# A change to a kernel

A Trainium2 kernel in raw Bass. Each change is traced through the code before it is run; then its result is given, and at the end why.

## The inputs

From the reference program:

~~~python
kernel_name = 'mk_gnn_preln_d2_gnn_r8_27dfb2'
~~~

The reference program's inputs, by name, type and shape:

~~~text
x: float32 [6250, 512]
src: int32 [100000]
dst: int32 [100000]
L0_gnn_W_src: float32 [512, 512]
L0_gnn_b_src: float32 [512]
L0_gnn_W_dst: float32 [512, 512]
L0_gnn_b_dst: float32 [512]
L0_gnn_W_val: float32 [512, 512]
L0_gnn_b_val: float32 [512]
L0_gnn_attn_l: float32 [8, 64]
L0_gnn_attn_r: float32 [8, 64]
L1_gnn_W1: float32 [512, 512]
L1_gnn_b1: float32 [512]
L1_gnn_W2: float32 [512, 512]
L1_gnn_b2: float32 [512]
~~~

## The kernel

This version passes the check below. Parts that the changes do not touch are left out, as marked.

~~~python
import numpy as np
import concourse.bass as bass
from concourse import mybir
from contextlib import ExitStack
F32 = mybir.dt.float32
BF16 = mybir.dt.bfloat16
F16 = mybir.dt.float16
I32 = mybir.dt.int32
ALU = mybir.AluOpType
ACT = mybir.ActivationFunctionType
AX = mybir.AxisListType
ds = bass.ds
P = 128
N, E, D, H = 6250, 100000, 512, 8
F = D // H
KC = D // P
TILES = -(-N // P)
NP = TILES * P
LAST = N - (TILES - 1) * P
J = -(-E // P)
EP = J * P
SLOTS = 8
BANKS = 4
HALF = D // 2 + H
AW = D + H
class Cut:
    def __init__(self, chunks):
        self.chunks = chunks
        self.edges = chunks * P
        self.groups = EP // self.edges
        self.slots = SLOTS // chunks
        unroll = 2 * self.slots
# ... lines 33 to 46 stand in the diff
HB = J // JB
EB = 13
EL_BATCHES = 18
# ... lines 50 to 54 left out
NA = -(-TILES // KT)
# ... lines 56 to 60 left out
class Step:
    def __init__(self, k, j, count, inner, turn=None):
        self.k, self.j, self.count, self.inner, self.turn = k, j, count, inner, turn
    def live(self, lag=0):
        return self.inner or 0 <= self.k - lag < self.count
    def past(self, n, lag=0):
        return self.inner or self.k - lag >= n
def pipelined(eng, count, unroll, lag, body, tail=0):
    lo = -(-(lag + unroll) // unroll) * unroll
# ... lines 70 to 79 stand in the diff
    with ctx:
        def sb(name, shape, dt=F32):
            return ctx.enter_context(nc.sbuf_tensor(name, shape, dt))
        def ps(name, shape):
            return ctx.enter_context(nc.psum_tensor(name, shape, F32))
        def sem(name):
            return ctx.enter_context(nc.semaphore(name))
        def dram(name, shape, dt=F32):
            return nc.dram_tensor(name, shape, dt, kind="Internal").ap()
        src_rows = dram("src_rows", [GROUPS, GE], I32)
        dst_rows = dram("dst_rows", [GROUPS, GE], I32)
# ... lines 91 to 96 stand in the diff
        h2_tab = dram("h2_tab", [NP, D])
        h3_tab = dram("h3_tab", [NP, D])
        big = sb("big", [P, TILES * AW])
        edge = sb("edge", [P, 2 * J * H])
        rows_w = sb("rows_w", [P, SLOTS, AW])
        wmat = sb("wmat", [P, KC, D + 2 * H])
# ... lines 103 to 112 left out
        gidx = [sb(f"gidx{c.chunks}", [P, c.blocks], I32) for c in (GAT, GCN)]
# ... lines 114 to 120 left out
        nmr = sb("nmr", [P, 2])
# ... lines 122 to 129 stand in the diff
        dinv = sb("dinv", [P, TILES])
# ... lines 131 to 133 left out
        el_idx = sb("el_idx", [P, 2, EB], I32)
        el_rows = sb("el_rows", [P, 2, EB * H])
# ... lines 136 to 141 stand in the diff
        tail_st = sb("tail_st", [P, 2, H])
        carry = sb("carry", [P, H])
        el = edge[:, 0:J * H].rearrange("p (j h) -> p j h", h=H)
# ... lines 145 to 150 stand in the diff
        dist = eler_hots[:, 4 * P:6 * P].rearrange("p (c n) -> p c n", c=2)
        stat = big[:, TILES * D:TILES * (D + 6)].rearrange("p (t s) -> p t s", s=6)
        ln = small[:, 0:4, :]
        iota_i = small[:, 4:7, :].rearrange("p s t -> p (s t)")[:, 0:P].bitcast(I32)
        W_src_sb = wmat[:, :, 0:D]
        rows = rows_w[:, :, 0:D]
# ... lines 157 to 162 stand in the diff
            def __call__(self, n):
                self.at += n
                assert self.at <= self.ap.shape[1]
                return self.ap[:, self.at - n:self.at]
# ... lines 167 to 174 stand in the diff
        step_of = flat_rows[:, 0:GCN.blocks * P].bitcast(I32)
# ... lines 176 to 180 left out
        part = Region(edge[:, J * H:2 * J * H])
# ... lines 182 to 189 left out
        part = Region(rows_w[:, 2:6, :].rearrange("p s n -> p (s n)"))
        b_f = part(2 * 2 * GE).rearrange("p (b s e) -> p b s e", b=2, s=2)
        part = Region(rows_w[:, 6:8, :].rearrange("p s n -> p (s n)"))
        hot_blk = part(JB * TILES).bitcast(BF16).rearrange("p (b j n) -> p b j n", b=2, j=JB)
        part = Region(rows_w[:, 2:6, :].rearrange("p s n -> p (s n)"))
# ... lines 195 to 197 left out
        part = Region(big[:, :])
# ... lines 199 to 204 left out
        halves = [slice(half * (J // 2), (half + 1) * (J // 2)) for half in range(2)]
        b_i = [part(c.blocks * 2 * c.edges).bitcast(I32).rearrange("p (b s e) -> p b s e", b=c.blocks, s=2)
               for c in (GAT, GCN)]
# ... lines 208 to 215 left out
        tr = [ps("tr0", [P, D]), ps("tr1", [P, D])]
        sm = [ps("sm0", [P, D]), ps("sm1", [P, D])]
        hist_ps = ps("hist_ps", [P, D])
# ... lines 219 to 224 stand in the diff
        borders_in, bval_in = sem("borders_in"), sem("bval_in")
        dve_setup, folded = sem("dve_setup"), sem("folded")
        x_in = [sem(f"x_in{c}") for c in range(TILES // XL + 1)]
        stat_set, ln_set, std_set, h_set, h_turned, hT_set, eler_set = map(sem, (
# ... lines 229 to 233 left out
        srcdst_in = [sem("srcdst_in0"), sem("srcdst_in1")]
        er_scattered, er_in, w_kept, el_idx_set, sc_idx_set = map(sem, (
            "er_scattered", "er_in", "w_kept", "el_idx_set", "sc_idx_set"))
        el_placed = sem("el_placed")
        w_in = [sem(f"w_in{k}") for k in range(GAT.blocks)]
        dve_prep, pe_prep, hot_set, hot_used, std_deg, er_idx_set, w_exp = map(sem, (
            "dve_prep", "pe_prep", "hot_set", "hot_used", "std_deg", "er_idx_set", "w_exp"))
        w_turned, w_placed, e_set, big_zeroed = map(sem, ("w_turned", "w_placed", "e_set", "big_zeroed"))
# ... lines 242 to 254 stand in the diff
        xr_in = [sem("xr_in0"), sem("xr_in1")]
        x1_kept = [sem("x1_kept0"), sem("x1_kept1")]
        mids = []
        for n in ("gcn1", "gcn2"):
            mids.append(dict(
                w_in=sem(f"{n}_w_in"), y_set=sem(f"{n}_y_set"), h_set=sem(f"{n}_h_set"), turned=sem(f"{n}_turned"),
                hT_set=sem(f"{n}_hT_set"), summed=sem(f"{n}_summed"), tab_set=sem(f"{n}_tab_set"),
                seeded=sem(f"{n}_seeded"), kept=[sem(f"{n}_kept0"), sem(f"{n}_kept1")]))
        b_in = [sem("b1_in"), sem("b2_in")]
        y_set, out_set = sem("y_set"), sem("out_set")
        x1_in = x_in + [sem(f"x1_in{n}") for n in range(len(x_in), OS)]
        x1_before = [16] * len(x_in) + [0] * (OS - len(x_in))
        x1_early_in, out_kept = sem("x1_early_in"), sem("out_kept")
        def slot_total(t, par, per=16):
            return (t - par) * (per // 2) + per
        def all_kept(eng, pair, per=16):
            eng.wait_ge(pair[0], per * ((TILES + 1) // 2))
            eng.wait_ge(pair[1], per * (TILES // 2))
        waits_passed = {eng: sem(f"waits_passed_{eng}") for eng in ("pool", "dve")}
        def wait_alone(name, eng, which, value):
            eng.wait_ge(which, value)
            eng.sem_inc(waits_passed[name], 1)
# ... lines 277 to 279 left out
        prep, pe_steps = [0], [0]
        marks = {}
        @block.vector
        def _(dve):
            def did(ins):
                prep[0] += 1
                ins.then_inc(dve_prep, 1)
                dve.wait_ge(dve_prep, prep[0])
            def issue(ins):
                prep[0] += 1
                ins.then_inc(dve_prep, 1)
# ... lines 291 to 299 left out
            for n, c in enumerate((GAT, GCN)):
# ... lines 301 to 303 left out
                counted, summed = first_i.bitcast(F32), last_i.bitcast(F32)
# ... lines 305 to 308 left out
                did(dve.tensor_copy(row[:, 1, 0:G], first_i))
                did(dve.tensor_copy(row[:, 0, 0:G], last_i))
# ... lines 311 to 316 stand in the diff
                marks[f"groups{n}"] = prep[0]
# ... lines 318 to 332 left out
            for n, c in enumerate((GAT, GCN)):
# ... lines 334 to 341 left out
                cols = stepcols[n][:, :, :]
# ... lines 343 to 348 stand in the diff
                marks[f"slots{n}"] = prep[0]
                turned()
                did(dve.memset(slot_i[n][0:1, 0:LAG], 0))
                for lo in range(0, c.blocks * P, D):
                    hi = min(lo + D, c.blocks * P)
# ... lines 354 to 441 left out
            def pick(s):
# ... lines 443 to 462 left out
                if s.live(3):
                    g, par = s.k - 3, (s.j - 3) % 2
                    dve.wait_ge(el_masked, g + 1)
                    dve.tensor_reduce(edge[:, ds(g * (Q * H) + J0 * H, Q * H)].rearrange("p (q h) -> p q h", h=H),
                                      picked[:, par, :, :, :].rearrange("p q a h -> p q h a"), AX.X, ALU.add).then_inc(el_picked, 1)
            pipelined(dve, PCOLS // Q, 4, 3, pick)
            dve.wait_ge(el_picked, PCOLS // Q)
            blocks = [(n, c, b) for n, c in enumerate((GAT, GCN)) for b in range(c.blocks)]
# ... lines 471 to 482 stand in the diff
                    to_turn(i + 1)
                n_w = min(P, c.steps - b * P)
# ... lines 485 to 491 stand in the diff
            dve.wait_ge(borders_in, 32)
# ... lines 493 to 557 left out
            for b in range(GAT.blocks):
                n_w = min(P, SP - b * P)
                for q in range(4):
                    i = 4 * b + q
                    dve.wait_ge(w_turned, i + 1)
# ... lines 563 to 602 stand in the diff
                    dve.wait_ge(m["turned"], t + 1)
                    if s.past(2, lag):
                        dve.wait_ge(m["summed"], t - 1)
                    dve.tensor_copy(rows[:, 4 + par, :], tr[par][:, :]).then_inc(m["hT_set"], 1)
# ... lines 607 to 613 left out
            def residual(s):
# ... lines 615 to 629 left out
                if s.live(3):
# ... lines 631 to 636 left out
                    dve.tensor_tensor(rstd[:, par:par + 1], small[:, 7, par:par + 1], dinv[:, ds(t, 1)],
                                      ALU.mult).then_inc(x1_rstd, 1)
                    dve.wait_ge(x1_rstd, 2 * t + 2)
                    dve.tensor_scalar(nmr[:, par:par + 1], mv[:, par, 0:1], rstd[:, par:par + 1], -1.0,
                                      ALU.mult, ALU.mult).then_inc(x1_nmr, 1)
# ... lines 642 to 648 stand in the diff
                if s.live():
                    t = s.k
                    dve.scalar_tensor_tensor(acc(t), acc(t), dinv[:, ds(t, 1)], bias[:, :],
                                             ALU.mult, ALU.add).then_inc(mids[1]["y_set"], 1)
# ... lines 653 to 659 stand in the diff
                if s.live():
                    t = s.k + base
                    dve.scalar_tensor_tensor(acc(t), acc(t), dinv[:, ds(t, 1)], bias[:, :],
                                             ALU.mult, ALU.add).then_inc(y_set, 1)
                if s.live(1):
                    t = s.k - 1 + base
                    dve.wait_ge(y_set, t + 1)
# ... lines 667 to 676 stand in the diff
            sp.dma_start(src_rows.rearrange("g e -> (g e)")[0:E].rearrange("(a n) -> a n", a=16),
                         src.rearrange("(a n) -> a n", a=16)).then_inc(edges_kept, 16)
# ... lines 679 to 705 left out
            for c in range(TILES // XL):
# ... lines 707 to 723 stand in the diff
            sp.wait_ge(dve_prep, marks["er_zero"])
            sp.dma_start(er_tab[0:EP, :].rearrange("(p j) h -> p (j h)", j=J),
                         er.rearrange("p j h -> p (j h)")).then_inc(er_zeroed, 16)
# ... lines 727 to 732 stand in the diff
                sp.dma_start(low_all[:, s.j, :], low_tab[ds(s.k * Q, Q), :].rearrange("q n -> (q n)").rearrange(
                    "(a n) -> a n", a=1).broadcast_to([P, Q * P])).then_inc(low_in[s.j], 16)
            pipelined(sp, PCOLS // Q, 4, 0, load_low)
# ... lines 736 to 747 stand in the diff
                    sp.wait_ge(m["tab_set"], t + 1)
                    sp.dma_start(tab[ds(t * P, P), :], rows[:, 6 + par, :]).then_inc(m["kept"][par], 16)
# ... lines 750 to 765 left out
            sp.dma_start(bias[:, :], on_all(b1)).then_inc(b_in[0], 16)
# ... lines 767 to 785 stand in the diff
                t = s.k
                sp.wait_ge(out_set, t + 1)
                sp.dma_start(out[ds(t * P, P), :], acc(t)).then_inc(out_kept, 16)
# ... lines 789 to 801 left out
        def _(pool):
# ... lines 803 to 821 left out
            pool.iota(step_of, pattern=[[1, GCN.blocks * P]], base=0, channel_multiplier=0).then_inc(step_of_set, 1)
            pool.wait_ge(h_set, TILES)
            for n, c in enumerate((GAT, GCN)):
# ... lines 825 to 830 stand in the diff
            pool.wait_ge(el_kept, 16)
            pool.wait_ge(edges_in, 16)
# ... lines 833 to 870 left out
            for b in range(GAT.blocks):
                if b >= 2:
# ... lines 873 to 897 stand in the diff
                    wait_alone("pool", pool, m["tab_set"], t + 1)
                    pool.tensor_tensor(acc(t), rows[:, 6 + par, :], rows[:, 6 + par, :], ALU.add).then_inc(m["seeded"], 1)
            def residual(s):
# ... lines 901 to 908 left out
                seed(mids[0], s, 5)
# ... lines 910 to 921 stand in the diff
# ... lines 922 to 948 left out
            def make_onehots(a):
                per = 2 // a["cut"].chunks
                def pair(s):
# ... lines 952 to 954 left out
                    for c in range(2):
                        act.activation(dist[:, c, :], iota[:, :], ACT.Abs,
                                       bias=a["ndrel"][:, ds(n * 2 + c, 1)]).then_inc(a["dist_set"], 1)
# ... lines 958 to 963 stand in the diff
                        half = s.j // WB
                        batch = s.turn * 2 + (half + 1)
# ... lines 966 to 1010 left out
        def _(pe):
# ... lines 1012 to 1075 left out
            def pick(s):
# ... lines 1077 to 1080 left out
                for q in range(Q):
                    for kt in range(KT):
                        for part in range(3):
                            last = pe.matmul(sum_ps[bank][:, q * NA * H:(q + 1) * NA * H],
                                             src_hot[:, par, kt, q * P:(q + 1) * P], el_parts[:, part, kt::KT, :],
                                             start=(kt == 0 and part == 0), stop=(kt == KT - 1 and part == 2))
                last.then_inc(el_summed, 1)
            pipelined(pe, PCOLS // Q, 4, 0, pick)
            i = 0
# ... lines 1090 to 1096 stand in the diff
                    last.then_inc(pe_prep, 1)
                    i += 1
            for n in range(3):
                pe.wait_ge(dve_prep, marks["ends"][n])
                for i in range(2):
                    last = pe.transpose(misc[0:H, i * P:(i + 1) * P], tail_st[:, i, :], ident[:, :])
# ... lines 1103 to 1106 left out
            for b in range(GAT.blocks):
                pe.wait_ge(w_in[b], 16)
                halves = w_rows[:, b % 2, :].rearrange("p (c e h) -> p c h e", c=2, h=H)
                for q in range(4):
# ... lines 1111 to 1113 left out
                    for n in range(4):
# ... lines 1115 to 1144 stand in the diff
                    if s.live(lag):
                        t, par = s.k - lag, (s.j - lag) % 2
                        pe.wait_ge(m["h_set"], t + 1)
                        if s.past(2, lag):
                            pe.wait_ge(m["hT_set"], t - 1)
                        turn(tr[par], 2 + par, m["turned"])
                    if s.live(lag + 1):
                        t, par = s.k - lag - 1, (s.j - lag - 1) % 2
                        pe.wait_ge(m["hT_set"], t + 1)
                        if s.past(2, lag + 1):
                            pe.wait_ge(m["tab_set"], t - 1)
# ... lines 1156 to 1164 stand in the diff
    import concourse.bacc as bacc
# ... lines 1166 to 1175 left out
~~~

## The check

Each version is built for the chip and then run in the instruction-level simulator with its race detector on. The run must end, and the outputs must be finite and agree with the reference within bounds. A version can fail by a data race, a semaphore race, a deadlock, NaN or inf, wrong values, a read of memory that it has not written, or a refusal by the build. The simulator fills memory that was never written with NaN and refuses most reads of bytes that still belong to an earlier tile. The race detector takes semaphore waits and drains, with what follows from them, as order. Queue order serves between TensorE's matmuls and transposes, except in the row-tile case below; on another engine it does not order a compute instruction's write after an earlier compute instruction's read, whatever the distance. It also counts as data races, when nothing orders them, two engines on one PSUM bank and 32-partition quadrant, reads included; two matmuls from different row tiles of one tiling mode into one bank and quadrant; and two Pool instructions in which different Q7 cores both read or both write the same 16 partitions, the cores being counted from each operand's start partition. A wait on an engine's compute instruction covers its earlier compute instructions. Most reads of SBUF or PSUM bytes last written under another tensor's name are refused, padding included.

## Change 1, to the kernel above

~~~diff
--- before.py
+++ after.py
@@ -33,14 +33,20 @@
         self.steps = -(-(self.groups + TILES - 1) // unroll) * unroll
         self.blocks = -(-self.steps // P)
 GAT, GCN = Cut(2), Cut(1)
+UNITS = J // 2
+RING = {2: 4, 1: 8}
 GE = GAT.edges
 GROUPS = GAT.groups
 SP = GAT.steps
 XL = 8
 OS = 8
-EARLY_X1 = 2 * J * H // D // XL * XL
-IDX = 16
+EARLY_X1 = 20
+IDX = 24
+PER_IDX = IDX // 2
+GPAD = -(-J // IDX) * IDX
 LAG = 2
+OFFS = 8
+MSGS = 3
 PAIRS = 3
 WB = 12
 JB = 17
@@ -70,10 +76,11 @@
     hi = lo + (count - tail - lo) // unroll * unroll
     for k in range(lo):
         body(Step(k, k % unroll, count, False, k // unroll))
-    with eng.Fori(0, (hi - lo) // unroll) as i:
-        for j in range(unroll):
-            body(Step(i * unroll + (lo + j), j, count, True, i + lo // unroll))
-    for k in range(hi, count + lag):
+    if hi > lo:
+        with eng.Fori(0, (hi - lo) // unroll) as i:
+            for j in range(unroll):
+                body(Step(i * unroll + (lo + j), j, count, True, i + lo // unroll))
+    for k in range(max(lo, hi), count + lag):
         body(Step(k, k % unroll, count, False, k // unroll))
 def build(nc, x, src, dst, W_src, b_src, W_dst, b_dst, W_val, b_val, attn_l, attn_r, W1, b1, W2, b2, out):
     ctx = ExitStack()
@@ -91,6 +98,9 @@
         el_tab = dram("el_tab", [NP, H])
         er_tab = dram("er_tab", [EP + NP, H])
         w_tab = dram("w_tab", [GROUPS, GE * H])
+        ends_tab = [dram(f"ends_tab{c.chunks}", [1, UNITS], I32) for c in (GAT, GCN)]
+        need_tab = [dram(f"need_tab{c.chunks}", [c.blocks, P], I32) for c in (GAT, GCN)]
+        slot_tab = [dram(f"slot_tab{c.chunks}", [c.blocks, P], I32) for c in (GAT, GCN)]
         low_tab = dram("low_tab", [PB * P, P], F16)
         v_tab = dram("v_tab", [NP, D])
         x1_tab = dram("x1_tab", [NP, D])
@@ -122,8 +132,11 @@
         epsc = sb("epsc", [P, 1])
         twoc = sb("twoc", [P, 1])
         eler_hots = sb("eler_hots", [P, TILES * 2 * H])
-        src_flat = sb("src_flat", [P, J], I32)
-        src_step = [sb(f"src_step{c.chunks}", [P, c.steps * c.chunks], I32) for c in (GAT, GCN)]
+        src_flat = sb("src_flat", [P, GCN.steps], I32)
+        need_i = [sb(f"need_i{c.chunks}", [P, c.blocks], I32) for c in (GAT, GCN)]
+        slotcol_i = [sb(f"slotcol_i{c.chunks}", [P, c.blocks], I32) for c in (GAT, GCN)]
+        ends_row = sb("ends_row", [1, UNITS + 1], I32)
+        src_group = sb("src_group", [P, GPAD], I32)
         ndrel = [sb(f"ndrel{c.chunks}", [P, c.steps * c.chunks]) for c in (GAT, GCN)]
         slot_i = [sb(f"slot_i{c.chunks}", [1, 8 + c.blocks * P], I32) for c in (GAT, GCN)]
         hist = sb("hist", [P, TILES])
@@ -136,6 +149,9 @@
         sc_rows = sb("sc_rows", [P, SB, H])
         sc_idx = sb("sc_idx", [P, SB], I32)
         row_idx = sb("row_idx", [P, 2, IDX], I32)
+        slot_row = [src_flat[0:1, 0:GAT.steps], src_flat[0:1, 0:GCN.steps]]
+        need_row = [src_flat[0:1, GAT.steps:GAT.steps + GAT.steps // 2],
+                    ndrel[0][0:1, 0:GCN.steps // 2].bitcast(I32)]
         edgecols_i = sb("edgecols_i", [P, 2], I32)
         edgecols = sb("edgecols", [P, 2])
         stepcols = [sb(f"stepcols{c.chunks}", [P, 6, c.blocks]) for c in (GAT, GCN)]
@@ -145,6 +161,9 @@
         top = edge[:, J * H:2 * J * H].rearrange("p (j h) -> p j h", h=H)
         w_step = edge[:, 0:SP * 2 * H].rearrange("p (w q) -> p w q", q=2 * H)
         w_rows = edge[:, SP * 2 * H:SP * 2 * H + 2 * GE * H].rearrange("p (b n) -> p b n", b=2)
+        msgs = edge[:, SP * 2 * H:SP * 2 * H + MSGS * 2 * AW].rearrange("p (m c n) -> p m c n", m=MSGS, n=AW)
+        gcn_ring = edge[:, 0:2 * RING[1] * D].rearrange("p (s n) -> p s n", n=D)
+        early_x1 = edge[:, 2 * RING[1] * D:2 * RING[1] * D + 8 * D].rearrange("p (s n) -> p s n", n=D)
         rden = edge[:, SP * 2 * H + 2 * GE * H:SP * 2 * H + 2 * GE * H + TILES * H].rearrange("p (t h) -> p t h", h=H)
         eler = eler_hots[:, :].rearrange("p (t q) -> p t q", q=2 * H)
         onehot = eler_hots[:, 0:4 * P].rearrange("p (b c n) -> p b c n", b=2, c=2)
@@ -157,6 +176,8 @@
         W_dst_sb = rows[:, 0:KC, :]
         attn_sb = rows[:, KC:KC + 2, :]
         bsd_sb = rows[:, KC + 2:KC + 4, :]
+        def x1_early(t):
+            return early_x1[:, t, :] if t < 8 else rows[:, t - 8, :] if t < 16 else wmat[:, t - 16, 0:D]
         class Region:
             def __init__(self, ap):
                 self.ap, self.at = ap, 0
@@ -167,8 +188,8 @@
         part = Region(edge[:, :])
         fold = part(KC * D).rearrange("p (k n) -> p k n", k=KC)
         bfold = part(2 * D).rearrange("p (s n) -> p s n", s=2)
-        g_i = [[src_step[1][0:1, 0:GAT.groups], src_step[1][0:1, GAT.groups:2 * GAT.groups]],
-               [src_step[0][0:1, 0:GCN.groups], ndrel[0][0:1, 0:GCN.groups].bitcast(I32)]]
+        g_i = [[src_group[0:1, 0:GAT.groups], src_group[0:1, GAT.groups:2 * GAT.groups]],
+               [ndrel[1][0:1, 0:GCN.groups].bitcast(I32), ndrel[0][0:1, 0:GCN.groups].bitcast(I32)]]
         g_row = [part(2 * c.blocks * P)[0:1, :].rearrange("p (s g) -> p s g", s=2) for c in (GAT, GCN)]
         assert part.at <= J * H
         flat_rows = rows_w[:, :, :].rearrange("p s n -> p (s n)")
@@ -219,6 +240,7 @@
         misc = ps("misc", [P, D])
         sum_ps, half_ps = mm + tr, sm + [hist_ps, misc]
         w_ps = [bank[:, 0:WB * 2 * H].rearrange("p (w q) -> p w q", q=2 * H) for bank in (sum_ps[3], half_ps[3])]
+        ends_kept, tabs_kept, tabs_in, chunks_in = map(sem, ("ends_kept", "tabs_kept", "tabs_in", "chunks_in"))
         pad_set, const_set, ident_set, edges_kept, fold_in, edges_in, dst_in = map(sem, (
             "pad_set", "const_set", "ident_set", "edges_kept", "fold_in", "edges_in", "dst_in"))
         firsts_in = [sem("firsts_in0"), sem("firsts_in1")]
@@ -242,13 +264,21 @@
         low_kept, src_hot_set, el_summed, a_hot_set, el_masked, el_picked = map(sem, (
             "low_kept", "src_hot_set", "el_summed", "a_hot_set", "el_masked", "el_picked"))
         low_in = [sem(f"low_in{b}") for b in range(4)]
+        gcn_rows_in = [sem(f"gcn_rows_in{u}") for u in range(RING[1])]
+        gat_rows_in = [sem(f"gat_rows_in{u}") for u in range(RING[2])]
+        w_col_set = sem("w_col_set")
+        idx_in = [sem("idx_in0"), sem("idx_in1")]
+        batches = [len(range(b * PER_IDX, UNITS, 2 * PER_IDX)) for b in range(2)]
         agg = []
-        for n, c in (("gat", 0), ("gcn1", 1), ("gcn2", 1)):
+        for n, (name, c) in enumerate((("gat", 0), ("gcn1", 1), ("gcn2", 1))):
+            units = RING[(GAT, GCN)[c].chunks]
             agg.append(dict(
-                cut=(GAT, GCN)[c], src=src_step[c], ndrel=ndrel[c], slot=slot_i[c],
-                rows_in=[sem(f"{n}_rows_in{u}") for u in range((GAT, GCN)[c].slots)],
-                idx_set=sem(f"{n}_idx_set"), dist_set=sem(f"{n}_dist_set"), onehot_set=sem(f"{n}_onehot_set"),
-                msg_set=sem(f"{n}_msg_set"), step_sum=sem(f"{n}_step_sum"), acc_added=sem(f"{n}_acc_added")))
+                cut=(GAT, GCN)[c], ndrel=ndrel[c], slot=slot_i[c], units=units, freed=1 + c,
+                rows_in=(gat_rows_in, gcn_rows_in)[c], idx_before=[16 * n * batches[b] for b in range(2)],
+                rows_before=[32 * (n == 2) * len(range(u, UNITS, units)) for u in range(units)],
+                rows_ready=sem(f"{name}_rows_ready"), slot_free=sem(f"{name}_slot_free"),
+                dist_set=sem(f"{name}_dist_set"), onehot_set=sem(f"{name}_onehot_set"),
+                msg_set=sem(f"{name}_msg_set"), step_sum=sem(f"{name}_step_sum"), acc_added=sem(f"{name}_acc_added")))
         xb_set, w_ps_set = sem("xb_set"), sem("w_ps_set")
         rden_set, xr_scaled, x1_set, x1_stat, x1_var, x1_std, x1_rstd, x1_nmr = map(sem, (
             "rden_set", "xr_scaled", "x1_set", "x1_stat", "x1_var", "x1_std", "x1_rstd", "x1_nmr"))
@@ -311,6 +341,8 @@
                 did(dve.scalar_tensor_tensor(counted, row[:, 0, 0:G], 1.0, row[:, 1, 0:G], ALU.add, ALU.subtract))
                 did(dve.tensor_tensor_scan(summed, ones[0:1, 0:1].to_broadcast([1, G]), counted, 0.0, ALU.mult, ALU.add))
                 did(dve.tensor_tensor(row[:, 0, 0:G], summed, counted, ALU.subtract))
+                did(dve.tensor_copy(first_i, summed))
+                marks[f"ends{n}"] = prep[0]
                 did(dve.tensor_tensor(summed, row[:, 1, 0:G], row[:, 0, 0:G], ALU.subtract))
                 did(dve.tensor_copy(row[:, 1, 0:1], summed[:, 0:1]))
                 did(dve.tensor_tensor(row[:, 1, 1:G], summed[:, 1:G], summed[:, 0:G - 1], ALU.subtract))
@@ -343,6 +375,14 @@
                 did(dve.tensor_copy(cols[:, 0:2, :], sm[1][:, 0:2 * c.blocks].rearrange("p (b v) -> p v b", v=2)))
                 did(dve.tensor_scalar(gidx[n][:, :], cols[:, 0, :], -1.0, None, ALU.add))
                 marks[f"gidx{n}"] = prep[0]
+                if n == 0:
+                    did(dve.tensor_copy(need_i[n][:, :], cols[:, 0, :]))
+                else:
+                    did(dve.tensor_scalar(need_i[n][:, :], gidx[n][:, :], 1, None, ALU.arith_shift_right))
+                    did(dve.tensor_scalar(need_i[n][:, :], need_i[n][:, :], 1.0, None, ALU.add))
+                did(dve.tensor_scalar(slotcol_i[n][:, :], gidx[n][:, :], (RING[2], 2 * RING[1])[n] - 1, None, ALU.bitwise_and))
+                did(dve.tensor_scalar(slotcol_i[n][:, :], slotcol_i[n][:, :], float((2 * AW, D)[n]), None, ALU.mult))
+                marks[f"slotcol{n}"] = prep[0]
                 did(dve.tensor_tensor(cols[:, 4, :], cols[:, 1, :], stepf[:, 0:c.blocks], ALU.add))
                 did(dve.tensor_scalar(tile0[n][:, :], cols[:, 4, :], float(P), None, ALU.mult))
                 did(dve.tensor_scalar(cols[:, 5, :], cols[:, 4, :], float(TILES - 1), float(AW), ALU.min, ALU.mult))
@@ -471,12 +511,17 @@
             def to_turn(i):
                 n, c, b = blocks[i]
                 if b == 0:
-                    dve.wait_ge(srcdst_in[n], 16 * 2 * c.blocks)
+                    if n == 1:
+                        dve.wait_ge(chunks_in, 32)
+                    dve.wait_ge(srcdst_in[n], 16 * c.blocks)
                 half = b_f[:, i % 2, :, 0:c.edges]
-                issue(dve.tensor_copy(half[:, 0, :], b_i[n][:, b, 0, :]))
+                if n == 1:
+                    issue(dve.tensor_copy(half[:, 0, :], b_i[n][:, b, 0, :]))
                 issue(dve.tensor_scalar(half[:, 1, :], b_i[n][:, b, 1, :], tile0[n][:, b:b + 1], -1.0,
                                         ALU.subtract, ALU.mult))
                 marks[f"block{i}"] = prep[0]
+            dve.wait_ge(ends_kept, 32)
+            issue(dve.memset(src_group[:, GCN.groups:GPAD], 0))
             to_turn(0)
             for i, (n, c, b) in enumerate(blocks):
                 if i + 1 < len(blocks):
@@ -485,7 +530,9 @@
                 turned()
                 got = tr[i % 2][:, 0:2 * c.edges].rearrange("p (s c w) -> p s w c", s=2, c=c.chunks)
                 at = slice(b * P * c.chunks, (b * P + n_w) * c.chunks)
-                issue(dve.tensor_copy(src_step[n][:, at].rearrange("p (w c) -> p w c", c=c.chunks), got[:, 0, 0:n_w, :]))
+                if n == 1:
+                    n_g = min(P, c.groups - b * P)
+                    issue(dve.tensor_copy(src_group[:, b * P:b * P + n_g], tr[i % 2][:, 0:n_g]))
                 issue(dve.tensor_copy(ndrel[n][:, at].rearrange("p (w c) -> p w c", c=c.chunks), got[:, 1, 0:n_w, :]))
             settle()
             marks["tables"] = prep[0]
@@ -563,40 +610,58 @@
                     dve.tensor_copy(w_step[:, b * P:b * P + n_w, 4 * q:4 * q + 4],
                                     tr[i % 2][:, :].rearrange("p (q w) -> p w q", q=4)[:, 0:n_w, :]).then_inc(w_placed, 1)
             dve.wait_ge(w_placed, 4 * GAT.blocks)
-            def aggregate(a, weighted):
-                per = 2 if weighted else 1
-                c, offs = a["cut"], [None]
-                banks = PAIRS if weighted else BANKS
+            def load_offs(a, k):
+                return nc.values_load_multi_w_load_instructions(
+                    a["slot"][0:1, ds(k, OFFS)], engines=(mybir.EngineType.DVE,), min_val=0,
+                    max_val=(TILES - 1) * AW, skip_runtime_bounds_check_because="clamped when the table is made")[1]
+            def aggregate_weighted(a):
+                offs, need, slot = [None], [None], [None]
                 def step(s):
-                    if weighted and s.live():
-                        w, u = s.k, s.j % c.slots
-                        dve.wait_ge(a["rows_in"][u], (w - u) * 8 + 32)
-                        view = rows[:, 2 * u:2 * u + 2, :].rearrange("p c (h f) -> p c h f", f=F)
+                    if s.j % OFFS == 0:
+                        if s.live():
+                            _, need[0] = nc.values_load_multi_w_load_instructions(
+                                need_row[0][:, ds(s.turn * WB + s.j // 2, OFFS // 2)],
+                                engines=(mybir.EngineType.DVE,), min_val=1, max_val=UNITS)
+                            _, slot[0] = nc.values_load_multi_w_load_instructions(
+                                slot_row[0][:, ds(s.k, OFFS)], engines=(mybir.EngineType.DVE,), min_val=0,
+                                max_val=(RING[2] - 1) * 2 * AW, skip_runtime_bounds_check_because="masked when the table is made")
+                        offs[0] = load_offs(a, s.k)
+                    if s.live():
                         weights = w_ps[s.j // WB][:, s.j % WB, :].rearrange("p (c h) -> p c h", c=2)
                         if s.j % WB == 0:
                             dve.wait_ge(w_ps_set, s.turn * 2 + (s.j // WB + 1))
-                        dve.tensor_tensor(view, view, weights.unsqueeze(3).to_broadcast([P, 2, H, F]),
-                                          ALU.mult).then_inc(a["msg_set"], 1)
-                        dve.tensor_copy(rows_w[:, 2 * u:2 * u + 2, D:AW], weights).then_inc(a["msg_set"], 1)
-                    if s.j % BANKS == 0:
-                        _, offs[0] = nc.values_load_multi_w_load_instructions(
-                            a["slot"][0:1, ds(s.k, BANKS)], engines=(mybir.EngineType.DVE,), min_val=0,
-                            max_val=(TILES - 1) * AW, skip_runtime_bounds_check_because="clamped when the table is made")
+                        if s.j % 2 == 0:
+                            dve.wait_ge(a["rows_ready"], need[0][s.j % OFFS // 2])
+                        got = flat_rows[:, ds(slot[0][s.j % OFFS], 2 * AW)].rearrange("p (c n) -> p c n", c=2)
+                        dve.tensor_tensor(msgs[:, s.j % MSGS, :, 0:D].rearrange("p c (h f) -> p c h f", f=F),
+                                          got[:, :, 0:D].rearrange("p c (h f) -> p c h f", f=F),
+                                          weights.unsqueeze(3).to_broadcast([P, 2, H, F]), ALU.mult).then_inc(a["msg_set"], 1)
                     if s.live(LAG):
-                        w, bank = s.k - LAG, (s.j - LAG) % banks
+                        w, bank = s.k - LAG, (s.j - LAG) % PAIRS
                         dve.wait_ge(a["step_sum"], w + 1)
                         if s.past(1, LAG):
-                            dve.wait_ge(a["acc_added"], per * w)
-                        o = offs[0][s.j % BANKS]
-                        if weighted:
-                            for half, bank_ps in enumerate((sum_ps[bank], half_ps[bank])):
-                                part = big[:, ds(o + half * (AW // 2), AW // 2)]
-                                dve.tensor_tensor(part, part, bank_ps[:, 0:AW // 2], ALU.add).then_inc(a["acc_added"], 1)
-                        else:
-                            dve.tensor_tensor(big[:, ds(o, D)], big[:, ds(o, D)], sum_ps[bank][:, :], ALU.add).then_inc(a["acc_added"], 1)
-                pipelined(dve, c.steps, 2 * WB if weighted else 2 * BANKS, LAG, step)
+                            dve.wait_ge(a["acc_added"], 2 * w)
+                        o = offs[0][s.j % OFFS]
+                        for half, bank_ps in enumerate((sum_ps[bank], half_ps[bank])):
+                            part = big[:, ds(o + half * (AW // 2), AW // 2)]
+                            dve.tensor_tensor(part, part, bank_ps[:, 0:AW // 2], ALU.add).then_inc(a["acc_added"], 1)
+                pipelined(dve, SP, 2 * WB, LAG, step)
+            def aggregate(a):
+                offs = [None]
+                def step(s):
+                    if s.j % OFFS == 0:
+                        offs[0] = load_offs(a, s.k)
+                    if s.live(LAG):
+                        w, bank = s.k - LAG, (s.j - LAG) % BANKS
+                        dve.wait_ge(a["step_sum"], w + 1)
+                        if s.past(1, LAG):
+                            dve.wait_ge(a["acc_added"], w)
+                        o = offs[0][s.j % OFFS]
+                        dve.tensor_tensor(big[:, ds(o, D)], big[:, ds(o, D)], sum_ps[bank][:, :], ALU.add).then_inc(a["acc_added"], 1)
+                pipelined(dve, a["cut"].steps, OFFS, LAG, step)
+            dve.wait_ge(tabs_in, 48)
             dve.wait_ge(big_zeroed, 1)
-            aggregate(agg[0], True)
+            aggregate_weighted(agg[0])
             def bank_out(m, s, lag):
                 if s.live(lag):
                     t, par = s.k - lag, (s.j - lag) % 2
@@ -642,7 +707,7 @@
                 bank_out(mids[0], s, 4)
             pipelined(dve, TILES, 2, 4, residual)
             dve.wait_ge(mids[0]["seeded"], TILES)
-            aggregate(agg[1], False)
+            aggregate(agg[1])
             dve.wait_ge(b_in[0], 16)
             dve.wait_ge(agg[1]["acc_added"], GCN.steps)
             def between(s):
@@ -653,7 +718,7 @@
                 bank_out(mids[1], s, 2)
             pipelined(dve, TILES, 2, 2, between)
             dve.wait_ge(mids[1]["seeded"], TILES)
-            aggregate(agg[2], False)
+            aggregate(agg[2])
             dve.wait_ge(b_in[1], 16)
             dve.wait_ge(agg[2]["acc_added"], GCN.steps)
             def finish(s, base, x1):
@@ -667,10 +732,10 @@
                     dve.scalar_tensor_tensor(acc(t), acc(t), 0.0, x1(s.k - 1, (s.j - 1) % OS),
                                              ALU.max, ALU.add).then_inc(out_set, 1)
             dve.wait_ge(x1_early_in, 16 * EARLY_X1)
-            pipelined(dve, EARLY_X1, OS, 1, lambda s: finish(s, 0, lambda k, slot: edge[:, ds(k * D, D)]))
+            pipelined(dve, EARLY_X1, OS, 1, lambda s: finish(s, 0, lambda k, slot: x1_early(k)))
             def loaded(k, slot):
                 dve.wait_ge(x1_in[slot], (k - slot) * (16 // OS) + (16 + x1_before[slot]))
-                return rows[:, slot, :]
+                return gcn_ring[:, slot, :]
             pipelined(dve, TILES - EARLY_X1, OS, 1, lambda s: finish(s, EARLY_X1, loaded))
         @block.sync
         def _(sp):
@@ -707,17 +772,31 @@
                 sp.dma_start(big[:, c * XL * D:(c + 1) * XL * D].rearrange("p (t d) -> p t d", d=D),
                              x[c * XL * P:(c + 1) * XL * P, :].rearrange("(t p) d -> p t d", p=P)).then_inc(x_in[c], 16)
             sp.dma_start(first(TILES - 1)[0:LAST, :], x[(TILES - 1) * P:N, :]).then_inc(x_in[TILES // XL], 16)
-            sp.dma_start(src_flat[:, :], src_rows.rearrange("g e -> (g e)").rearrange("(p j) -> p j", j=J)).then_inc(edges_in, 16)
+            sp.dma_start(src_flat[:, 0:J], src_rows.rearrange("g e -> (g e)").rearrange("(p j) -> p j", j=J)).then_inc(edges_in, 16)
             sp.wait_ge(folded, 10)
             sp.dma_start(wmat[:, :, 0:D], W_val.rearrange("(k p) n -> p k n", p=P)).then_inc(wval_in, 16)
             with nc.allow_non_contiguous_dma(reason="single dst at the borders of partitions"):
                 sp.dma_start(edgecols_i[1:P, 0:1], dst_flat[0:P - 1, J - 1:J]).then_inc(borders_in, 16)
                 sp.dma_start(edgecols_i[0:P - 1, 1:2], dst_flat[1:P, 0:1]).then_inc(borders_in, 16)
+                for n in range(2):
+                    sp.wait_ge(dve_prep, marks[f"ends{n}"])
+                    ends = g_i[n][0] if n == 0 else g_i[n][0].rearrange("a (u two) -> a u two", two=2)[:, :, 1]
+                    sp.dma_start(ends_tab[n], ends).then_inc(ends_kept, 16)
+                for n in range(2):
+                    sp.wait_ge(dve_prep, marks[f"slotcol{n}"])
+                    sp.dma_start(need_tab[n].rearrange("b p -> p b"), need_i[n][:, :]).then_inc(tabs_kept, 16)
+                    sp.dma_start(slot_tab[n].rearrange("b p -> p b"), slotcol_i[n][:, :]).then_inc(tabs_kept, 16)
             def keep_v(s):
                 t, par = s.k, s.j
                 sp.wait_ge(v_set, 2 * t + 2)
                 sp.dma_start(v_tab[ds(t * P, P), :], rows[:, par, :]).then_inc(v_kept[par], 16)
             pipelined(sp, TILES, 2, 0, keep_v)
+            sp.wait_ge(h_set, TILES)
+            src_chunks = src_rows.rearrange("g (c e) -> (g c) e", e=P)
+            whole = GCN.groups // P
+            sp.dma_start(b_i[1][:, 0:whole, 0, :], src_chunks[0:whole * P, :].rearrange(
+                "(b p) e -> p b e", p=P)).then_inc(chunks_in, 16)
+            sp.dma_start(b_i[1][0:GCN.groups - whole * P, whole, 0, :], src_chunks[whole * P:, :]).then_inc(chunks_in, 16)
             sp.wait_ge(eler_set, TILES)
             sp.dma_start(el_tab.rearrange("(t p) h -> p t h", p=P), eler[:, :, 0:H]).then_inc(el_kept, 16)
             sp.dma_start(wmat[:, :, 0:D], W1.rearrange("(k p) n -> p k n", p=P)).then_inc(mids[0]["w_in"], 16)
@@ -727,6 +806,37 @@
             sp.wait_ge(dve_prep, marks["low_T"])
             sp.dma_start(low_tab.rearrange("(b r) n -> r b n", r=P), low_T[:, :, :]).then_inc(low_kept, 16)
             sp.wait_ge(low_kept, 16)
+            def load_tabs(n):
+                steps = (GAT, GCN)[n].steps
+                sp.wait_ge(ends_kept, 32)
+                sp.wait_ge(tabs_kept, 64)
+                sp.dma_start(ends_row[:, 0:UNITS], ends_tab[n]).then_inc(tabs_in, 16)
+                sp.dma_start(slot_row[n], slot_tab[n].rearrange("b p -> (b p)")[0:steps].rearrange(
+                    "(a n) -> a n", a=1)).then_inc(tabs_in, 16)
+                with nc.allow_non_contiguous_dma(reason="the count of every second step"):
+                    sp.dma_start(need_row[n], need_tab[n].rearrange("b p -> (b p)")[0:steps].rearrange(
+                        "(a n two) -> a n two", a=1, two=2)[:, :, 1]).then_inc(tabs_in, 16)
+            def load_idx(at, b):
+                sp.dma_start(row_idx[:, b, :], src_group[:, ds(at, IDX)]).then_inc(idx_in[b], 16)
+            def relay(a, done):
+                units, freed, free = a["units"], a["freed"], [None]
+                def step(s):
+                    g, u = s.k, s.j % units
+                    sp.wait_ge(a["rows_in"][u], (g - u) * (32 // units) + (32 + a["rows_before"][u]))
+                    sp.sem_inc(a["rows_ready"], 1)
+                    if s.j % PER_IDX == 0 and (s.inner or g + PER_IDX < UNITS):
+                        load_idx((s.turn * 2 + (s.j // PER_IDX + 1)) * IDX, (s.j // PER_IDX + 1) % 2)
+                    if s.j % 4 == 0:
+                        lo = freed if not s.inner and g == 0 else 0
+                        n = 4 if s.inner else min(4, UNITS - g)
+                        _, ends = nc.values_load_multi_w_load_instructions(
+                            ends_row[:, ds(g + lo - freed, n - lo)], engines=(mybir.EngineType.SP,), min_val=1,
+                            max_val=a["cut"].steps)
+                        free[0] = (None,) * lo + tuple(ends)
+                    if s.past(freed):
+                        sp.wait_ge(done, free[0][s.j % 4])
+                        sp.sem_inc(a["slot_free"], 1)
+                pipelined(sp, UNITS, 2 * PER_IDX, 0, step)
             def load_low(s):
                 if s.past(4):
                     sp.wait_ge(src_hot_set, (s.k - 3) * KT)
@@ -736,12 +846,18 @@
             sp.wait_ge(er_scattered, 16 * TILES)
             sp.dma_start(er.rearrange("p j h -> p (j h)"),
                          er_tab[0:EP, :].rearrange("(p j) h -> p (j h)", j=J)).then_inc(er_in, 16)
+            sp.wait_ge(dve_prep, marks["tables"])
+            load_idx(0, 0)
+            sp.wait_ge(el_placed, EL_BATCHES)
+            load_tabs(0)
             by_part = w_tab.rearrange("g n -> (g n)").rearrange("(p n) -> p n", p=P)
             for half, at in enumerate(halves):
                 at = slice(at.start * H, at.stop * H)
                 sp.wait_ge(w_exp, half + 1)
                 sp.dma_start(by_part[:, at], edge[:, at]).then_inc(w_kept, 16)
+            relay(agg[0], agg[0]["msg_set"])
             sp.wait_ge(rden_set, 2)
+            load_tabs(1)
             def keep_table(m, tab, s, lag):
                 if s.live(lag):
                     t, par = s.k - lag, (s.j - lag) % 2
@@ -767,19 +883,25 @@
             sp.wait_ge(mids[0]["summed"], TILES)
             sp.dma_start(wmat[:, :, 0:D], W2.rearrange("(k p) n -> p k n", p=P)).then_inc(mids[1]["w_in"], 16)
             all_kept(sp, x1_kept)
-            def fetch_early(s):
-                sp.wait_ge(agg[1]["acc_added"], s.k * 32 + 32)
-                sp.dma_start(edge[:, ds(s.k * D, D)], x1_tab[ds(s.k * P, P), :]).then_inc(x1_early_in, 16)
-            assert 32 * EARLY_X1 <= GCN.steps
-            pipelined(sp, EARLY_X1, 2, 0, fetch_early)
+            sp.wait_ge(tabs_in, 96)
+            load_idx(0, 0)
+            relay(agg[1], agg[1]["step_sum"])
+            for t in range(8):
+                sp.dma_start(x1_early(t), x1_tab[t * P:(t + 1) * P, :]).then_inc(x1_early_in, 16)
             def between(s):
                 keep_table(mids[1], h3_tab, s, 0)
             pipelined(sp, TILES, 2, 0, between)
             sp.wait_ge(mids[1]["y_set"], TILES)
             sp.dma_start(bias[:, :], on_all(b2)).then_inc(b_in[1], 16)
+            load_idx(0, 0)
+            all_kept(sp, mids[1]["kept"])
+            sp.wait_ge(mids[1]["seeded"], TILES)
+            for t in range(8, EARLY_X1):
+                sp.dma_start(x1_early(t), x1_tab[t * P:(t + 1) * P, :]).then_inc(x1_early_in, 16)
+            relay(agg[2], agg[2]["step_sum"])
             sp.wait_ge(agg[2]["acc_added"], GCN.steps)
             def load_x1(k, slot):
-                sp.dma_start(rows[:, slot, :], x1_tab[ds((k + EARLY_X1) * P, P), :]).then_inc(x1_in[slot], 16)
+                sp.dma_start(gcn_ring[:, slot, :], x1_tab[ds((k + EARLY_X1) * P, P), :]).then_inc(x1_in[slot], 16)
             for slot in range(OS):
                 load_x1(slot, slot)
             def keep_early(s):
@@ -825,6 +947,8 @@
                 pool.wait_ge(dve_prep, marks[f"gidx{n}"])
                 for b in range(c.blocks):
                     for s, tab in enumerate((src_rows, dst_rows)):
+                        if s == 0:
+                            continue
                         by_group = tab if c.chunks == 2 else tab.rearrange("g (c e) -> (g c) e", e=c.edges)
                         pool.indirect_dma_start(b_i[n][:, b, s, :], None, by_group,
                                                 bass.IndirectOffsetOnAxis(ap=gidx[n][:, b:b + 1], axis=0)).then_inc(srcdst_in[n], 16)
@@ -873,25 +997,22 @@
                     pool.wait_ge(w_turned, 4 * (b - 1))
                 pool.indirect_dma_start(w_rows[:, b % 2, :], None, w_tab,
                                         bass.IndirectOffsetOnAxis(ap=gidx[0][:, b:b + 1], axis=0)).then_inc(w_in[b], 16)
-            def gather(tab, a):
-                c = a["cut"]
-                per = IDX // c.chunks
+            def gather(tab, a, ring):
                 def step(s):
-                    w, u, b = s.k, s.j % c.slots, s.j // per
-                    if s.past(c.slots):
-                        wait_alone("pool", pool, a["step_sum"], w - c.slots + 1)
-                    if s.j % per == 0:
-                        pool.tensor_copy(row_idx[:, b, :], a["src"][:, ds(w * c.chunks, IDX)]).then_inc(a["idx_set"], 1)
-                        wait_alone("pool", pool, a["idx_set"], s.turn * 2 + (b + 1))
-                    for i in range(c.chunks):
-                        slot, n = u * c.chunks + i, (s.j % per) * c.chunks + i
+                    g, u, b = s.k, s.j % a["units"], s.j // PER_IDX
+                    if s.past(a["units"]):
+                        wait_alone("pool", pool, a["slot_free"], g - a["units"] + 1)
+                    if s.j % PER_IDX == 0:
+                        wait_alone("pool", pool, idx_in[b], s.turn * 16 + (16 + a["idx_before"][b]))
+                    for i in range(2):
+                        n = s.j % PER_IDX * 2 + i
                         pool.indirect_dma_start(
-                            rows[:, slot, :], None, tab,
+                            ring[:, 2 * u + i, :], None, tab,
                             bass.IndirectOffsetOnAxis(ap=row_idx[:, b, n:n + 1], axis=0)).then_inc(a["rows_in"][u], 16)
-                pipelined(pool, c.steps, 2 * per, 0, step)
+                pipelined(pool, UNITS, 2 * PER_IDX, 0, step)
             pool.wait_ge(dve_prep, marks["tables"])
             all_kept(pool, v_kept)
-            gather(v_tab, agg[0])
+            gather(v_tab, agg[0], rows)
             def seed(m, s, lag):
                 if s.live(lag):
                     t, par = s.k - lag, (s.j - lag) % 2
@@ -910,12 +1031,14 @@
             pipelined(pool, TILES, 2, 5, residual)
             all_kept(pool, mids[0]["kept"])
             all_kept(pool, x1_kept)
-            gather(h2_tab, agg[1])
+            pool.wait_ge(mids[0]["seeded"], TILES)
+            gather(h2_tab, agg[1], gcn_ring)
             def between(s):
                 seed(mids[1], s, 3)
             pipelined(pool, TILES, 2, 3, between)
             all_kept(pool, mids[1]["kept"])
-            gather(h3_tab, agg[2])
+            pool.wait_ge(mids[1]["seeded"], TILES)
+            gather(h3_tab, agg[2], gcn_ring)
         @block.scalar
         def _(act):
             act.wait_ge(const_set, 9)
@@ -958,6 +1081,9 @@
                     act.wait_ge(a["dist_set"], 2 * n + 2)
                     if s.past(2):
                         act.wait_ge(a["step_sum"], per * (n - 1))
+                    if per == 1:
+                        act.activation(msgs[:, s.j % MSGS, :, D:AW], w_step[:, ds(n, 1), :].rearrange("p w (c h) -> p (w c) h", c=2),
+                                       ACT.Copy).then_inc(w_col_set, 1)
                     act.activation(onehot[:, s.j % 2, :, :], dist[:, :, :], ACT.Relu,
                                    bias=ones[:, 0:1], scale=-1.0).then_inc(a["onehot_set"], 1)
                     if per == 1 and s.j % WB == 2:
@@ -1090,7 +1216,7 @@
             for c in (GAT, GCN):
                 for b in range(c.blocks):
                     pe.wait_ge(dve_prep, marks[f"block{i}"])
-                    for s in range(2):
+                    for s in range(1 if c.chunks == 2 else 0, 2):
                         for h in range(c.chunks):
                             last = pe.transpose(tr[i % 2][:, (c.chunks * s + h) * P:(c.chunks * s + h + 1) * P],
                                                 b_f[:, i % 2, s, h * P:(h + 1) * P], ident[:, :])
@@ -1115,30 +1241,41 @@
                         c, h = divmod(4 * q + n, H)
                         last = pe.transpose(tr[i % 2][:, n * P:(n + 1) * P], halves[:, c, h, :], ident[:, :])
                     last.then_inc(w_turned, 1)
-            def aggregate(a, weighted):
-                c = a["cut"]
-                per, banks = (2, PAIRS) if weighted else (1, BANKS)
+            def aggregate_weighted(a):
                 def step(s):
-                    w, u, bank = s.k, s.j % c.slots, s.j % banks
-                    if weighted:
-                        pe.wait_ge(a["onehot_set"], w + 1)
-                        pe.wait_ge(a["msg_set"], 2 * w + 2)
-                        hots = [onehot[:, s.j % 2, n, :] for n in range(2)]
-                    else:
-                        pe.wait_ge(a["onehot_set"], s.turn * (c.slots // 2) + (s.j // 2 + 1))
-                        pe.wait_ge(a["rows_in"][u], (w - u) * 2 + 16)
-                        hots = [onehot[:, s.j // 2 % 2, s.j % 2, :]]
-                    if s.past(banks):
-                        pe.wait_ge(a["acc_added"], per * (w - banks + 1))
-                    halves = ((sum_ps[bank], 0, AW // 2), (half_ps[bank], AW // 2, AW)) if weighted else ((sum_ps[bank], 0, D),)
-                    for n, hot in enumerate(hots):
-                        for bank_ps, lo, hi in halves:
-                            last = pe.matmul(bank_ps[:, 0:hi - lo], hot, rows_w[:, c.chunks * u + n, lo:hi],
-                                             start=(n == 0), stop=(n == c.chunks - 1))
+                    w, bank = s.k, s.j % PAIRS
+                    pe.wait_ge(a["onehot_set"], w + 1)
+                    pe.wait_ge(w_col_set, w + 1)
+                    pe.wait_ge(a["msg_set"], w + 1)
+                    if s.past(PAIRS):
+                        pe.wait_ge(a["acc_added"], 2 * (w - PAIRS + 1))
+                    for n in range(2):
+                        for bank_ps, lo, hi in ((sum_ps[bank], 0, AW // 2), (half_ps[bank], AW // 2, AW)):
+                            last = pe.matmul(bank_ps[:, 0:hi - lo], onehot[:, s.j % 2, n, :], msgs[:, s.j % MSGS, n, lo:hi],
+                                             start=(n == 0), stop=(n == 1))
                     last.then_inc(a["step_sum"], 1)
-                pipelined(pe, c.steps, 4 * PAIRS if weighted else 8, 0, step)
+                pipelined(pe, SP, 4 * PAIRS, 0, step)
+            def aggregate(a):
+                need, slot = [None], [None]
+                def step(s):
+                    w, bank = s.k, s.j % BANKS
+                    if s.j == 0:
+                        _, need[0] = nc.values_load_multi_w_load_instructions(
+                            need_row[1][:, ds(s.turn * (OFFS // 2), OFFS // 2)], engines=(mybir.EngineType.PE,),
+                            min_val=1, max_val=UNITS)
+                        _, slot[0] = nc.values_load_multi_w_load_instructions(
+                            slot_row[1][:, ds(w, OFFS)], engines=(mybir.EngineType.PE,), min_val=0,
+                            max_val=(2 * RING[1] - 1) * D, skip_runtime_bounds_check_because="masked when the table is made")
+                    if s.j % 2 == 0:
+                        pe.wait_ge(a["onehot_set"], s.turn * (OFFS // 2) + (s.j // 2 + 1))
+                        pe.wait_ge(a["rows_ready"], need[0][s.j // 2])
+                    if s.past(BANKS):
+                        pe.wait_ge(a["acc_added"], w - BANKS + 1)
+                    pe.matmul(sum_ps[bank][:, :], onehot[:, s.j // 2 % 2, s.j % 2, :], edge[:, ds(slot[0][s.j], D)],
+                              start=True, stop=True).then_inc(a["step_sum"], 1)
+                pipelined(pe, a["cut"].steps, OFFS, 0, step)
             pe.wait_ge(w_placed, 4 * GAT.blocks)
-            aggregate(agg[0], True)
+            aggregate_weighted(agg[0])
             def dense_layer(m, lag):
                 pe.wait_ge(m["w_in"], 16)
                 def step(s):
@@ -1156,9 +1293,10 @@
                         product(mm[par][:, :], 4 + par, lambda k: wmat[:, k, 0:D], m["summed"])
                 pipelined(pe, TILES, 2, lag + 1, step)
             dense_layer(mids[0], 0)
-            aggregate(agg[1], False)
+            pe.wait_ge(tabs_in, 96)
+            aggregate(agg[1])
             dense_layer(mids[1], 0)
-            aggregate(agg[2], False)
+            aggregate(agg[2])
 _INS = ["x", "src", "dst", "L0_gnn_W_src", "L0_gnn_b_src", "L0_gnn_W_dst", "L0_gnn_b_dst", "L0_gnn_W_val", "L0_gnn_b_val",
         "L0_gnn_attn_l", "L0_gnn_attn_r", "L1_gnn_W1", "L1_gnn_b1", "L1_gnn_W2", "L1_gnn_b2"]
 def kernel(**inputs):
~~~

### Trace

1. Diff inventory.
 - Constants: UNITS=391, RING={2:4,1:8}, IDX=24, PER_IDX=12, GPAD=792, OFFS=8, MSGS=3, EARLY_X1=20. `pipelined` skips an empty Fori.
 - DRAM: `ends_tab`, `need_tab`, `slot_tab`. SBUF: `src_flat` 832 wide, `need_i`, `slotcol_i`, `ends_row`, `src_group`; `src_step` goes. Views: `slot_row`, `need_row`, `msgs`, `gcn_ring`, `early_x1`, `g_i`.
 - Semaphores: ends/tabs/chunks, `idx_in`, `w_col_set`, shared GCN `rows_in`, `rows_ready`, `slot_free`.
 - DVE: end counts, need and slot columns, `src_group` build, split aggregates, new early x1 reads.
 - SP: table stores, chunk loads, `load_tabs`, `load_idx`, `relay`, x1 loads.
 - Pool: src gathers dropped, gathers per unit. ACT: weight columns into `msgs`. PE: fewer transposes, dynamic ring slots.

2. Shapes. J=782, TILES=49, AW=520. GAT: 391 groups, steps ceil(439/8)*8=440, 4 blocks. GCN: 782 groups, 832 steps, 7 blocks. `edge` has 12512 columns. `msgs` spans 7040..10160, the GCN ring 0..8192, `early_x1` 8192..12288, `rden` 11136..11528. `need_row[0]` ends at 660 of 832; `need_row[1]` takes 416 of `ndrel[0]`'s 880. All fit, and SBUF shrinks because 1712 columns of `src_step` leave.

3. End counts. `counted` is last-first+1 and `summed` its inclusive scan, so `first_i` receives the steps finished through each group. It overwrites `counted` only after `row[:,0]` was formed. GCN takes index 1 of each two, 391 values. `first_i` lies in `src_group` or `ndrel[1]`. Could DVE overwrite it before the DMA reads it? `dve.wait_ge(ends_kept, 32)` precedes the memset and all `ndrel` writes, so both stores have landed.

4. Need and slot columns. GAT need=gidx+1, slot=(gidx&3)*1040, at most 3120+1040=4160=8*520. GCN need=(gidx>>1)+1, at most 391, slot=(gidx&15)*512, at most 7680. Pool writes chunk i of unit g at ring index 2(g%8)+i, the same as (2g+i)&15. The four stores give `tabs_kept` 64, as awaited.

5. `src_group`. Six whole blocks and 14 rows load with `chunks_in` 32. Rows 14..127 of block 6 get no src DMA, yet `to_turn` converts all 128. Are they NaN? They are read as int32, so any old bits convert to a finite number; the transpose sends them to columns 14..127, and only `tr[:, 0:14]` is copied. The bytes belong to `big`, which x filled through column 25088 before `h_set`; the region's exact offset is in left-out lines. The printed lines show no fault. Columns 782..791 are memset, so batch 32 (768..792) is initialised. `srcdst_in` falls to 16 per block, matching Pool's `continue`.

6. Index batches. Relay loads batch 1 at g=0. The loop has lo=24, hi=384; g=372 loads batch 32, and g=384 loads none. Batch counts are 17 and 16, as `batches` computes. Is a buffer overwritten under a gather? At g=12m relay has waited the rows of every earlier unit, so batch m-1 is consumed. Pool's wait `turn*16+16+before` matches for all three passes.

7. Ring handshake. GAT unit 4 on u=0: relay waits (4-0)*8+32=64, two DMAs per unit. After it, `slot_free` counts units through g-1; Pool waits g-3 before unit g, which covers unit g-4. For GCN, (8-0)*4+32=64. The second GCN pass adds `rows_before`, 32 per earlier use. For GAT the end loads at g=0 are `ends[0:3]` behind one None, at g=4 `ends[3:7]`, at g=388 three values. Indices agree.

8. Deadlock question: DVE at step 2i waits for the need of 2i+1, perhaps unit g while step 2i is in g-1. Relay raises `rows_ready` to g+1 before waiting ends[g-1]; its preceding wait is ends[g-2], at most 2i, already in `msg_set`. GCN lags one more. No cycle. Pool's four or eight units ahead suffice.

9. Message buffers. Before message w, DVE waited `step_sum` for w-3 in iteration w-1. ACT waits n-1, so n-2 is done. With three buffers both are safe. ACT writes columns D:AW, DVE 0:D; PE waits `w_col_set`, `msg_set` and `onehot_set`. `msgs` covers old `w_rows`, whose transposes lie behind `w_placed`; ACT's own initial wait is in left-out lines. Its later `w_ps` refill is also left out; at j%12==2 the printed `step_sum` wait already covers all reads of the previous half.

10. Table reads. DVE: lo=48, hi=432, tail to 441. The load at 432 ends at 440 of `slot_row` and 220 of `need_row`; at k=440 only `load_offs` runs, ending 448 of 520. GCN ends at 840 of 904. `load_tabs(1)` follows `rden_set`, hence after GAT's readers of `src_flat` and `ndrel[0]`. PE and SP wait 96 before use. DVE reads SBUF `got` and PSUM weights, a legal pair.

11. Ring reuse between passes. Pool enters agg[1] after kept and seeded, so `w_step` and `msgs` are dead. It enters agg[2] after `mids[1]["kept"]`, which follows relay(agg[1]) and all its PE reads. Shared `rows_in` increments therefore do not mix.

12. Final x1. Early tiles 0..7 load after relay(agg[1]) into 8192.., where `rden` was last read in residual. Tiles 8..19 enter `rows` and `wmat` after kept and seeded, hence after the dense layer. `finish` with 20, unroll 8, lag 1 has lo=hi=16, so no Fori and `x1_early` gets integers. Late loads reuse ring slots 0..7 after all `acc_added`; 29 tiles follow. Left-out store loops take the constant.

13. SP order. SP waits `slotcol1` before `keep_v`. W_val and the borders are issued earlier, and DVE prints its slot setup before its tile work, so no cycle shows. Semaphores grow by about two.

14. Forecast. No printed place leads to a fault. The riskiest access is the ring overwrite by Pool's gathers while DVE or PE reads; it is closed by `sp.wait_ge(done, free[0][s.j % 4])` and then `slot_free`. Remaining doubt: left-out ACT lines and the many loaded register values in DVE's loop. A pass is expected.

Verdict before the run: it passes the check (chance of passing: 77 in 100).

### Result

The version passed the check. It also gave the right result on a Trainium2 chip.

## Why change 1 passed

A near version failed with a data race:

~~~text
RaceCondition: Single-core race (core 0)
WRITE(rows_w) without proper synchronization with prior op READ(rows_w) which is Pool instruction #2083, but this WRITE is only synchronized with Pool instructions through #2081. The current op is SDMA packets on HWDGE queue of SP (qSPDynamicHW) engines 0,1,2,3,4,5,6,7,8,9,10,11,12,13,14,15 (#514 on engine 0).
Prior Instruction I-9513 :  PL TensorTensor out=[dt.float32@big_set+24960:[[25480, 128], [1, 512]]] in=[dt.float32@rows_w_set+3120:[[4160, 128], [1, 512]], dt.float32@rows_w_set+3120:[[4160, 128], [1, 512]]] op=AluOpType.add  update:S[gcn2_seeded]++1
[cut]
~~~

From that version to this one:

~~~diff
--- before.py
+++ after.py
@@ -896,4 +896,5 @@
             load_idx(0, 0)
             all_kept(sp, mids[1]["kept"])
+            sp.wait_ge(mids[1]["seeded"], TILES)
             for t in range(8, EARLY_X1):
                 sp.dma_start(x1_early(t), x1_tab[t * P:(t + 1) * P, :]).then_inc(x1_early_in, 16)
~~~

The break that the near version shows is the early x1 load into `rows`. In `for t in range(8, EARLY_X1)`, t=14 and t=15 write `rows[:, 6, :]` and `rows[:, 7, :]`. In the second dense layer those slots have two independent readers: SP's store to `h3_tab`, counted by `kept`, and Pool's `seed`, counted by `seeded`. Both start after `tab_set`, so a finished store says nothing about Pool's read.

The near version had only `all_kept(sp, mids[1]["kept"])`. Its message names a Pool `TensorTensor` reading `rows_w_set+3120`, which is 6*520, slot 6. It writes `big_set+24960`, which is 48*520, tile 48, the last seed, and it raises `gcn2_seeded`. The racing write is an SP DMA, ordered with Pool only through #2081 while the read is #2083. The t=14 load is the writer: of the SP loads printed from the second dense layer on, it alone targets slot 6, and the added wait stands directly before its loop. The added `sp.wait_ge(mids[1]["seeded"], TILES)` waits for all 49 seeds. The rule, that a write must be ordered, by waits or drains and what follows from them, after every earlier read by another engine, comes from the message and the check's text.

Ring reuse during the gathers is held by `sp.wait_ge(done, free[0][s.j % 4])`, then `slot_free`. Index buffers are held by the waits on `rows_in` and `idx_in`. The chip result of this version is right; none is shown for the near version.

The trace in hindsight. The forecast was right. Step 12 decided the case the near version exposes: tiles 8..19 load "after kept and seeded". It names both waits but does not say that Pool reads slots 6 and 7 independently of the store, nor that `kept` alone would leave that read open. Step 14 ranked the gather ring as riskiest instead; its handshake, recounted in step 7, holds.

Steps 5, 9 and 12 rested partly on left-out lines: the offset of `b_i` in `big`, ACT's initial wait and `w_ps` refill, and the store loops. The pass leaves no failure from those under the check, nor from the loaded register values doubted in step 14.

To carry over. When a change loads a DMA into a buffer that an earlier phase used, list every engine that read each slot and find, for each, a wait or an explicit drain, or what follows from them, that orders the load after the read: a store's completion count does not by itself cover a Pool read that started from the same semaphore value.
